# A change to a kernel

A Trainium2 kernel in Tile for eight cores. Each change is traced through the code before it is run; then its result is given, and at the end why.

## The inputs

From the reference program:

~~~python
kernel_name = 'mk_conv_preact_d2_conv_nchw384_r2_940166'
~~~

The reference program's inputs, by name, type and shape, before any split over the cores:

~~~text
x: bfloat16 [32, 192, 56, 56]
L0_conv_weight: bfloat16 [192, 1, 31, 31]
L0_conv_bias_term: bfloat16 [192]
L1_conv_weight_coord: bfloat16 [1, 4, 2]
L1_conv_radius: bfloat16 [1, 4, 1, 1]
L1_conv_weights: bfloat16 [1, 192, 4]
~~~

## The kernel

This version passes the check below.

~~~python
import contextlib
import concourse.bass as bass
from concourse import mybir
from concourse.libnrt import PhysicalAddress, get_dma_mask_from_physical, logical_to_physical_core_id
NARMS = 512
ET = mybir.EngineType
ALU = mybir.AluOpType
ACTF = mybir.ActivationFunctionType
BF = mybir.dt.bfloat16
F32 = mybir.dt.float32
B, H, W = 32, 56, 56
CH = 24
NG, GC = 4, 6
NPAIR = CH // 2
UB = 16
NU = NG * 2
K0, Q0, S0, PAD0 = 31, 16, 72, 40
K1, Q1, S1, PAD1 = 11, 6, 64, 50
L0 = PAD0 + 2 * Q0 * S0 + 64
L1 = PAD1 + 2 * Q1 * S1 + 64
J = W // 2
EPS = 1e-5
NT0 = 6
NX = 5
FREED_INC = 2
NST = 3
def input_shard_spec():
    c8 = ("core_a", "core_b", "hbm")
    return {
        "x": (None, c8, None, None),
        "L0_conv_weight": (c8, None, None, None),
        "L0_conv_bias_term": (c8,),
        "L1_conv_weights": (None, c8, None),
    }
def kernel(tc, ins, outs):
    nc = tc.nc
    out = outs[0]
    x = ins["x"]
    w0, bias, w1 = ins["L0_conv_weight"], ins["L0_conv_bias_term"], ins["L1_conv_weights"]
    wcoord, radius = ins["L1_conv_weight_coord"], ins["L1_conv_radius"]
    f0d = nc.dram_tensor("f0d", [CH, L0], BF, kind="Internal")
    f1d = nc.dram_tensor("f1d", [CH, L1], BF, kind="Internal")
    NR = NPAIR * 2
    yd = [nc.dram_tensor(f"yd{k}", [UB, 2, H, W], BF, kind="Internal") for k in range(NR)]
    xt = x[0:1].tensor
    with (
        tc.sbuf_pool(name="const", bufs=1) as const,
        tc.sbuf_pool(name="t1sp", bufs=4) as t1sp,
        tc.sbuf_pool(name="dif", bufs=3) as dif,
        tc.sbuf_pool(name="x1p", bufs=3) as x1p,
        tc.sbuf_pool(name="mid", bufs=2) as mid,
        tc.sbuf_pool(name="yop", bufs=6) as yop,
        tc.sbuf_pool(name="small", bufs=3) as small,
        tc.tile_pool(name="psm", bufs=1, space=bass.MemoryType.PSUM) as psm,
        tc.tile_pool(name="psc", bufs=2, space=bass.MemoryType.PSUM) as psc,
        tc.tile_pool(name="pss", bufs=2, space=bass.MemoryType.PSUM) as pss,
        tc.sbuf_pool(name="stgp", bufs=1) as stgp,
        contextlib.ExitStack() as late,
    ):
        stage = [stgp.tile([128, 7, H * W // 4], BF, name=f"stage{k}") for k in range(NST)]
        cc = late.enter_context(
            tc.collective(replica_groups=[list(range(8))], shared_outs=[t[:] for t in stage], sems=2 * NR - NST)
        )
        arrived, freed = cc.sems[:NR], cc.sems[NR:]
        late.enter_context(tc.manual_schedule())
        xin = const.tile([128, NX, 3, UB, W], BF, name="xin")
        def load_x(eng, u, b0, nb):
            g, hb = u // 2, u % 2
            for p in range(3):
                for h in range(2):
                    eng.dma_start(
                        out=xin[64 * h : 64 * h + H, u % NX, p, b0 : b0 + nb],
                        in_=bass.AP(
                            xt, (g * GC + 2 * p + h) * H * W + (UB * hb + b0) * CH * H * W,
                            [[W, H], [CH * H * W, nb], [1, W]],
                        ),
                    )
        xnb = [const.tile([128, 3, 2, 2, J + 2, 8], BF, name=f"xnb{k}") for k in range(2)]
        x1nb = [const.tile([128, GC, 2, J + 2, 8], BF, name=f"x1nb{k}") for k in range(2)]
        flat = [t[0:CH].rearrange("p c r j b -> p (c r j b)") for t in x1nb]
        w0s, f1, f0 = flat[0][:, 0 : K0 * K0], flat[0][:, 1024 : 1024 + L1], flat[1][:, 0:L0]
        nc.sync.dma_start(out=w0s, in_=w0.rearrange("c o h w -> c (o h w)"))
        ones = const.tile([128, 3 * UB * W // 16], BF, name="ones")
        nc.vector.memset(ones[:], 1.0)
        load_x(nc.scalar, 0, 0, UB)
        def load_pads(u):
            for h in range(2):
                nc.sync.dma_start(out=xin[64 * h + H : 64 * h + 64, u].rearrange("p a b x -> p (a b x)"), in_=ones[:])
        load_pads(0)
        nc.gpsimd.memset(f0, 0.0)
        nc.gpsimd.memset(f1, 0.0)
        lin = const.tile([4, K1], F32, name="lin")
        nc.gpsimd.iota(lin[:], [[1, K1]], base=0, channel_multiplier=0, allow_small_or_imprecise_dtypes=True)
        nc.vector.tensor_copy(
            f0[:, PAD0 + S0 : PAD0 + 2 * Q0 * S0].rearrange("c (dx t) -> c dx t", t=S0)[:, :, 0:K0],
            w0s.rearrange("c (dy dx) -> c dx dy", dx=K0),
        )
        nc.sync.dma_start(out=f0d[:, :], in_=f0)
        t0r = const.tile([128, NT0, 2 * Q0, S0], BF, name="t0r")
        t0sr = const.tile([128, NT0, Q0, 64], BF, name="t0sr")
        def load_t0(p):
            rows = 64 if p < NT0 else H
            for h in range(2):
                nc.sync.dma_start(
                    out=t0r[64 * h : 64 * h + rows, p % NT0].rearrange("p a b -> p (a b)"),
                    in_=bass.AP(f0d, (2 * p + h) * L0, [[1, rows], [1, 2 * Q0 * S0]]),
                )
        def sum_t0(eng, p):
            tv = t0r[:, p % NT0].rearrange("p (k r) u -> p k r u", r=2)
            eng.tensor_tensor(t0sr[:, p % NT0], tv[:, :, 0, 0:64], tv[:, :, 1, 0:64], ALU.add)
        load_t0(0)
        wc = const.tile([4, 2], BF, name="wc")
        rad = const.tile([4, 1], BF, name="rad")
        w1s = const.tile([4, CH], BF, name="w1s")
        nc.sync.dma_start(out=wc[:], in_=wcoord.rearrange("o p t -> (o p) t"))
        nc.sync.dma_start(out=rad[:], in_=radius.rearrange("o p a b -> (o p) (a b)"))
        with nc.allow_non_contiguous_dma(reason="96 elements"):
            nc.sync.dma_start(out=w1s[:], in_=w1.rearrange("o c p -> (o p) c"))
        n0, n1 = 3 * W, 2 * W
        onesA = const.tile([128, 128], F32, name="onesA")
        onesB = const.tile([128, 128], F32, name="onesB")
        epst = const.tile([128, 1], F32, name="epst")
        nc.gpsimd.memset(epst[:], EPS)
        inv_n = 1.0 / (GC * H * W)
        onesF = const.tile([128, 128], F32, name="onesF")
        for t in (onesA, onesB, onesF):
            nc.gpsimd.memset(t[:], 0.0)
        for h in range(2):
            nc.gpsimd.memset(onesA[64 * h : 64 * h + H, :], n0 * inv_n)
            nc.gpsimd.memset(onesF[64 * h : 64 * h + H, :], W * inv_n)
            nc.gpsimd.memset(onesB[64 * h : 64 * h + H, 64 * h : 64 * h + 64], n1 * inv_n)
        for k in range(2):
            for q in (0, J + 1):
                nc.gpsimd.memset(xnb[k][:, :, :, :, q, :], 0.0)
        fl = const.tile([128, 64], F32, name="fl")
        nc.gpsimd.iota(fl[:], [[1, 64]], base=0, channel_multiplier=1, allow_small_or_imprecise_dtypes=True)
        fa = const.tile([128, 64], F32, name="fa")
        nc.gpsimd.tensor_scalar(fa[:], fl[:], float(H - 1), None, ALU.is_equal)
        nc.gpsimd.tensor_scalar(fl[:], fl[:], float(H - 1 + 64), None, ALU.is_equal)
        flip = const.tile([128, 64], BF, name="flip")
        nc.gpsimd.tensor_tensor(flip[:], fa[:], fl[:], ALU.add)
        flipb = const.tile([128, NPAIR, 64], BF, name="flipb")
        nc.gpsimd.tensor_copy(flipb[:], flip[:].unsqueeze(1).to_broadcast([128, NPAIR, 64]))
        for h in range(2):
            nc.sync.dma_start(
                out=flipb[64 * h + H : 64 * h + H + 1],
                in_=bass.AP(bias[0:1].tensor, h, [[0, 1], [2, NPAIR], [0, 64]]),
            )
        dd_w = None
        def make_f1():
            nonlocal dd_w
            wcf = const.tile([4, 2], F32, name="wcf")
            nc.vector.tensor_copy(wcf[:], wc[:])
            radf = const.tile([4, 1], F32, name="radf")
            nc.vector.tensor_copy(radf[:], rad[:])
            nc.vector.reciprocal(radf[:], radf[:])
            w1f = const.tile([4, CH], F32, name="w1f")
            nc.vector.tensor_copy(w1f[:], w1s[:])
            nc.vector.tensor_scalar(lin[:], lin[:], 2.0 / (K1 - 1), -1.0, ALU.mult, ALU.add)
            d1 = const.tile([4, K1], F32, name="d1")
            d2 = const.tile([4, K1], F32, name="d2")
            for d, k in ((d1, 0), (d2, 1)):
                nc.vector.tensor_scalar(d[:], lin[:], wcf[:, k : k + 1], None, ALU.subtract)
                nc.vector.scalar_tensor_tensor(d[:], d[:], -1.0, d[:], ALU.mult, ALU.max)
            dd = const.tile([4, K1, K1], F32, name="dd")
            nc.vector.tensor_tensor(
                dd[:], d1[:].unsqueeze(2).to_broadcast([4, K1, K1]), d2[:].unsqueeze(1).to_broadcast([4, K1, K1]), ALU.add
            )
            nc.vector.tensor_scalar(dd[:], dd[:], radf[:, 0:1], -1.0, ALU.mult, ALU.mult)
            nc.vector.tensor_scalar(dd[:], dd[:], 1.0, 0.0, ALU.add, ALU.max)
            dd_w = dd, w1f
        def finish_f1():
            dd, w1f = dd_w
            pk = pss.tile([CH, K1 * K1], F32, name="pstat")
            nc.tensor.matmul(pk[:], w1f[:], dd[:].rearrange("p i j -> p (i j)"), start=True, stop=True)
            nc.vector.tensor_copy(
                f1[:, PAD1 + S1 : PAD1 + 2 * Q1 * S1].rearrange("c (dx t) -> c dx t", t=S1)[:, :, 0:K1],
                pk[:].rearrange("c (i j) -> c i j", j=K1),
            )
            nc.sync.dma_start(out=f1d[:, :], in_=f1)
        def bn0(u, st, ms):
            for m in ms:
                nc.vector.bn_stats(
                    out=st[:, 2 * m : 2 * m + 2].rearrange("p b k -> p (b k)"),
                    in_=xin[:, u % NX, :, 2 * m : 2 * m + 2, :].rearrange("p a b x -> p a x b"),
                )
        def bn0_pair(pp, st):
            for m in range(8):
                nc.vector.bn_stats(
                    out=st[:, pp, 2 * m : 2 * m + 2].rearrange("p b k -> p (b k)"),
                    in_=xin[:, 0, pp, 2 * m : 2 * m + 2, :].rearrange("p b x -> p x b"),
                )
        def bn1(x1, pp, st):
            for m in range(4):
                nc.vector.bn_stats(
                    out=st[:, pp, 2 * m : 2 * m + 2].rearrange("p b k -> p (b k)"),
                    in_=x1[:, 2 * pp : 2 * pp + 2, :, :, 2 * m : 2 * m + 2].rearrange("p c j r b -> p c (j r) b"),
                )
        def pre(st, n, tag):
            q = small.tile(list(st.shape[:-1]), F32, name="q" + tag)
            ix = (slice(None),) * (len(st.shape) - 1)
            nc.vector.tensor_tensor(q[:], st[ix + (1,)], st[ix + (1,)], ALU.mult)
            nc.vector.scalar_tensor_tensor(st[ix + (2,)], st[ix + (2,)], 1.0 / n, q[:], ALU.mult, ALU.add)
        def stat_mm(ones_t, parts, nb):
            ps = pss.tile([128, nb, 2], F32, name="pstat")
            for k, v in enumerate(parts):
                nc.tensor.matmul(ps[:], ones_t[:], v, start=(k == 0), stop=(k == len(parts) - 1))
            return ps
        def post1(ps, nb, tag):
            mv = small.tile([128, nb, 2], F32, name="mv" + tag)
            nc.vector.tensor_copy(mv[:], ps[:])
            var = small.tile([128, nb], F32, name="var" + tag)
            nc.vector.scalar_tensor_tensor(var[:], mv[:, :, 0], -1.0, mv[:, :, 0], ALU.mult, ALU.mult)
            nc.vector.tensor_tensor(var[:], mv[:, :, 1], var[:], ALU.add)
            nc.vector.tensor_scalar(var[:], var[:], 0.0, None, ALU.max)
            nc.scalar.activation(var[:], var[:], ACTF.Sqrt, bias=epst[:, 0:1])
            return mv, var
        def post2(mv, var, nb, tag):
            nc.vector.reciprocal(var[:], var[:])
            nb_t = small.tile([128, nb], F32, name="nb" + tag)
            nc.vector.scalar_tensor_tensor(nb_t[:], mv[:, :, 0], -1.0, var[:], ALU.mult, ALU.mult)
            return var, nb_t
        def norm_op(eng, o, i, sc, b):
            rstd, nb_t = sc
            if eng == "act":
                nc.scalar.activation(o, i, ACTF.Identity, scale=rstd[:, b : b + 1], bias=nb_t[:, b : b + 1])
            else:
                e = nc.vector if eng == "dve" else nc.gpsimd
                e.tensor_scalar(o, i, rstd[:, b : b + 1], nb_t[:, b : b + 1], ALU.mult, ALU.add)
        def norm0_op(eng, u, b, sc):
            norm_op(
                eng, xnb[u % 2][:, :, :, b // 8, 1 : J + 1, b % 8].rearrange("p a r j -> p a j r"),
                xin[:, u % NX, :, b, :].rearrange("p a (j r) -> p a j r", r=2), sc, b,
            )
        def norm1_op(eng, u, b, sc):
            norm_op(
                eng, x1nb[u % 2][:, :, :, 1 : J + 1, b].rearrange("p c r j -> p c j r"), x1s[u][:, :, :, :, b], sc, b
            )
        def mm_set(ps, taps, weight, rhs, started):
            for m, (k, lo, hi) in enumerate(taps):
                for i in range(2):
                    for j in range(2):
                        nc.tensor.matmul(
                            ps[64 * j : 64 * j + 64, i, lo:hi], weight(i, j, k), rhs(i, j, lo + k, hi + k),
                            start=(m == 0 and not started), stop=(m == len(taps) - 1), skip_group_check=True,
                        )
        def tap_list(kmin, kmax, zmin, zmax):
            order = [0] + [k for k in range(kmin, kmax + 1) if k]
            return [(k, max(0, zmin - k), min(J, zmax + 1 - k)) for k in order]
        R = lambda i: slice(64 * i, 64 * i + H)
        class StepA:
            def __init__(self, k):
                self.k, self.u, self.pp = k, k // 3, k % 3
                self.p = 3 * (self.u // 2) + self.pp
                self.q = Q0
            def diffs(self):
                xn = xnb[self.u % 2]
                e, o = xn[:, self.pp, 0], xn[:, self.pp, 1]
                self.dA = dif.tile([128, 2, J, 8], BF, name="dA")
                nc.vector.tensor_tensor(self.dA[:], e[:, :, 1 : J + 1], o[:, :, 1 : J + 1], ALU.subtract)
                self.dC = dif.tile([128, 2, J + 1, 8], BF, name="dC")
                nc.vector.tensor_tensor(self.dC[:], e[:, :, 1 : J + 2], o[:, :, 0 : J + 1], ALU.subtract)
            def res(self, i, j):
                rows = slice(64 * i, 64 * i + H + 1)
                v = xin[rows, self.u % NX, self.pp, 8 * j : 8 * j + 8, :]
                return flipb[rows, self.p], v.rearrange("p b (j r) -> p r j b", r=2)
            def wt(self, i, j, k):
                return t0r[R(i), self.p % NT0, k, 0:64]
            def ws(self, i, j, k):
                return t0sr[R(i), self.p % NT0, k]
            def od(self, i, j, a, b):
                return xnb[self.u % 2][R(i), self.pp, 1, j, 1 + a : 1 + b]
            def outv(self, r):
                return x1s[self.u][:, 2 * self.pp : 2 * self.pp + 2, :, r, :]
        class StepB(StepA):
            def __init__(self, k):
                super().__init__(k)
                self.q = Q1
            def diffs(self):
                xn = x1nb[self.u % 2]
                cs = slice(2 * self.pp, 2 * self.pp + 2)
                self.dA = dif.tile([128, 2, J, 8], BF, name="dA")
                nc.vector.tensor_tensor(self.dA[:], xn[:, cs, 0, 1 : J + 1], xn[:, cs, 1, 1 : J + 1], ALU.subtract)
                self.dC = dif.tile([128, 2, J + 1, 8], BF, name="dC")
                nc.vector.tensor_tensor(self.dC[:], xn[:, cs, 0, 1 : J + 2], xn[:, cs, 1, 0 : J + 1], ALU.subtract)
            def res(self, i, j):
                return flip[R(i)], x1s[self.u][R(i), 2 * self.pp + j].rearrange("p j r b -> p r j b")
            def wt(self, i, j, k):
                return t1[R(i), 2 * self.p + j, k]
            def ws(self, i, j, k):
                return t1s[self.p][R(i), j, k]
            def od(self, i, j, a, b):
                return x1nb[self.u % 2][R(i), 2 * self.pp + j, 1, 1 + a : 1 + b]
            def outv(self, r):
                return self.yo[:].rearrange("p (i b) (j r) -> p r i j b", i=2, r=2)[:, r]
        def mm_M(s):
            h = s.q // 2
            s.M = psm.tile([128, 2, 64, 8], F32, name="accm")
            mm_set(s.M, tap_list(-h, s.q - h - 1, 0, J - 1), lambda i, j, k: s.ws(i, j, k + h), s.od, False)
        def mm_E(s):
            h = s.q // 2
            s.EO = psc.tile([128, 2, 64, 8], F32, name="acc")
            for i in range(2):
                for j in range(2):
                    w, r = s.res(i, j)
                    nc.tensor.matmul(
                        s.EO[64 * j : 64 * j + 64, i, 0 : 2 * J].rearrange("p (r j) b -> p r j b", r=2), w, r,
                        start=True, stop=False, skip_group_check=True,
                    )
            mm_set(s.EO, tap_list(1 - h, s.q - h - 1, 0, J - 1),
                   lambda i, j, k: s.wt(i, j, 2 * (k + h)), lambda i, j, a, b: s.dA[R(i), j, a:b], True)
        def mm_O(s):
            h = s.q // 2
            mm_set(s.EO[:, :, J : 2 * J], tap_list(-h, s.q - h - 1, -1, J - 1),
                   lambda i, j, k: s.wt(i, j, 2 * (k + h) + 1), lambda i, j, a, b: s.dC[R(i), j, 1 + a : 1 + b], True)
        def evac_M(s):
            s.ms = mid.tile([128, 2, J, 8], F32, name="ms")
            nc.scalar.activation(s.ms[:], s.M[:, :, 0:J], ACTF.Copy)
        def evac(s, r):
            nc.vector.tensor_tensor(s.outv(r), s.EO[:, :, r * J : (r + 1) * J], s.ms[:], ALU.add)
        def copies(k):
            late = {0: [], NR - 5: [NR - 6, NR - 5], NR - 4: [], NR - 2: [], NR - 1: [NR - 3, NR - 2, NR - 1]}
            return [StepB(c) for c in late.get(k, [k - 1])]
        def gather(s):
            k, p, hb, yo = s.k, s.p, s.u % 2, s.yo
            b0 = UB * hb
            st = stage[k % NST]
            for arm in tc.SwitchCoreId([ET.Pool, ET.SP], n=NARMS):
                r = arm.logical % 8
                l0 = arm.logical - r
                def link(a, b):
                    pa, pb = (logical_to_physical_core_id(l0 + q, arm.node_id_4) for q in (a, b))
                    t = PhysicalAddress.from_phys(pb, node_id=arm.pa.node_id)
                    m = get_dma_mask_from_physical(pa, pb)
                    return dict(pid=t.pnc, routing_id=t.rid, dma_engine_mask=m), m.bit_count()
                if r == 0:
                    if k == 0:
                        cc.wait_entry_barrier(synchronizes=[])
                    for h in range(2):
                        nc.sync.dma_start(
                            out=out[b0 : b0 + UB, 2 * p + h].rearrange("b y x -> y b x"), in_=yo[64 * h : 64 * h + H]
                        )
                    if k >= NST:
                        cc.wait_inc(freed[k - NST], FREED_INC, block_collective=True)
                    if k >= NST - 1 and k + 1 < NR:
                        f = k + 1 - NST
                        cc.remote_sem_update_broadcast(freed[f], release=[stage[f % NST][:]])
                    for c in copies(k):
                        sc = stage[c.k % NST]
                        cc.wait_inc(arrived[c.k], sum(link(q, 0)[1] for q in range(1, 8)), acquire=[sc[:]])
                        for q in range(1, 8):
                            nc.sync.dma_start(
                                out=bass.AP(
                                    out[0:1].tensor, (UB * (c.u % 2) * 8 * CH + CH * q + 2 * c.p) * H * W,
                                    [[8 * CH * H * W, UB], [H * W // 4, 8], [1, H * W // 4]],
                                ),
                                in_=sc[:, q - 1],
                            )
                else:
                    for h in range(2):
                        nc.sync.dma_start(
                            out=yd[k][:, h].rearrange("b y x -> y b x"), in_=yo[64 * h : 64 * h + H]
                        )
                    if k >= NST:
                        cc.wait_inc(freed[k - NST], FREED_INC, block_collective=True)
                    cc.remote_dma(
                        st[:, r - 1],
                        yd[k][:].rearrange("b c (q y) x -> (b c q) (y x)", q=4),
                        remote_sem=arrived[k], **link(r, 0)[0],
                    )
        LAG = 5
        def bn0_plan(s):
            lo, hi = range(4), range(4, 8)
            first = {0: [(1, range(8))], 1: [], 2: [(2, lo)], 3: [(2, hi)], 4: [(3, lo)], 5: [(3, hi)]}
            if s.k in first:
                return first[s.k]
            return [(s.u + 2, (lo, hi)[s.pp])] if s.u + 2 < NU and s.pp < 2 else []
        x1s, st0, st1, sc0, sc1, t1s = {}, {}, {}, {}, {}, {}
        def new_st0(u):
            st0[u] = small.tile([128, UB, 3], F32, name="st0")
        def mm_st0(u):
            return stat_mm(onesA, [st0[u][:, :, 1:3]], UB)
        def mm_st1(u):
            return stat_mm(onesB, [st1[u][:, pp, :, 1:3] for pp in range(3)], 8)
        sum_t0(nc.gpsimd, 0)
        stf = small.tile([128, 3, UB, 3], F32, name="stf")
        psf = pss.tile([128, UB, 2], F32, name="pstat")
        for pp in range(3):
            bn0_pair(pp, stf)
            pre(stf[:, pp], W, "f")
            nc.tensor.matmul(psf[:], onesF[:], stf[:, pp, :, 1:3], start=(pp == 0), stop=(pp == 2))
        sc0[0] = post2(*post1(psf, UB, "0"), UB, "0")
        for b in range(UB):
            norm0_op("act" if b % 5 < 2 else "dve", 0, b, sc0[0])
        load_x(nc.sync, 1, 0, UB)
        load_pads(1)
        for p in (1, 2):
            load_t0(p)
            sum_t0(nc.gpsimd, p)
        seq = [StepA(k) for k in range(LAG)]
        for k in range(LAG, 3 * NU):
            seq += [StepB(k - LAG), StepA(k)]
        last = 3 * NU - 1
        seq += [StepB(k) for k in range(3 * NU - LAG, 3 * NU)]
        seq = seq[:-10] + [StepB(k) if b else StepA(k) for b, k in (
            (0, last - 2), (1, last - 6), (0, last - 1), (1, last - 5), (1, last - 4), (0, last),
            (1, last - 3), (1, last - 2), (1, last - 1), (1, last))]
        isA = lambda s: type(s) is StepA
        seq[0].diffs()
        make_f1()
        t1 = const.tile([128, CH, 2 * Q1, S1], BF, name="t1")
        load_x(nc.sync, 2, 0, UB)
        load_pads(2)
        def load_rest():
            for k in range(2):
                for q in (0, J + 1):
                    nc.gpsimd.memset(x1nb[k][:, :, :, q, :], 0.0)
            load_t0(3)
            load_x(nc.sync, 3, 0, UB)
            load_pads(3)
            load_t1(0)
            load_t0(4)
            load_t0(5)
            load_x(nc.sync, 4, 0, UB)
            load_pads(4)
            load_t1(GC)
        def load_t1(c0):
            for h in range(2):
                nc.sync.dma_start(
                    out=t1[64 * h : 64 * h + 64, c0 : c0 + GC].rearrange("p c a b -> p c (a b)"),
                    in_=bass.AP(f1d, c0 * L1, [[1, 64], [L1, GC], [1, 2 * Q1 * S1]]),
                )
        def sum_t1(p):
            if p in t1s or p >= NPAIR:
                return
            t1s[p] = t1sp.tile([128, 2, Q1, S1], BF, name="t1s")
            tv = t1[:, 2 * p : 2 * p + 2].rearrange("p c (k r) u -> p c k r u", r=2)
            for j in range(2):
                nc.gpsimd.tensor_tensor(t1s[p][:, j], tv[:, j, :, 0], tv[:, j, :, 1], ALU.add)
        act_q = []
        dve_q = []
        ready_mm, ready_post = [], []
        def run_q(cap):
            while act_q and cap > 0:
                cap -= act_q[0][2]
                act_q.pop(0)[3]()
        def stat0(u):
            def f1():
                mv, var = post1(mm_st0(u), UB, "0")
                def f2():
                    sc0[u] = post2(mv, var, UB, "0")
                    nd = 3 if u in (1, 2) else 0
                    for b in range(nd):
                        dve_q.append(lambda b=b: norm0_op("dve", u, b, sc0[u]))
                    for b in range(nd, UB):
                        act_q.append((0, u, 0.42, lambda b=b: norm0_op("act", u, b, sc0[u])))
                return f2
            return f1
        def stat1(u):
            def f1():
                mv, var = post1(mm_st1(u), 8, "1")
                def f2():
                    sc1[u] = post2(mv, var, 8, "1")
                    nd = 5 if u == NU - 1 else 2
                    if u == NU - 1:
                        nd -= 1
                        norm1_op("pool", u, nd, sc1[u])
                    for b in range(nd):
                        dve_q.append(lambda b=b: norm1_op("dve", u, b, sc1[u]))
                    act_q[:0] = [
                        (1, u, 0.56, lambda b=b: norm1_op("act", u, b, sc1[u])) for b in range(nd + (u == NU - 1), 8)
                    ]
                return f2
            return f1
        act_late = False
        n_fin = len(seq) - 4
        pend_gather = []
        later = [(2 * LAG + 1 + 2 * i, lambda c0=c0: load_t1(c0)) for i, c0 in enumerate((2 * GC, 3 * GC))]
        for n, s in enumerate(seq):
            nxt = seq[n + 1] if n + 1 < len(seq) else None
            mm_M(s)
            evac_M(s)
            soon = bool(act_q) and act_q[0][0] == 1
            run_q(3.4 if soon else (1.6 if act_late else 2.6) if isA(s) else 1.6)
            act_late = soon
            new_mm = []
            if isA(s):
                if s.pp == 0:
                    x1s[s.u] = x1p.tile([128, GC, J, 2, 8], BF, name="x1")
                    st1[s.u] = small.tile([128, 3, 8, 3], F32, name="st1")
                for u, m in bn0_plan(s):
                    if u not in st0:
                        new_st0(u)
                    bn0(u, st0[u], m)
                    if 7 in m:
                        pre(st0[u], n0, "0")
                        new_mm.append(stat0(u))
            else:
                s.yo = yop.tile([128, UB, W], BF, name="yo")
            mm_E(s)
            posts, ready_post = ready_post, []
            if isA(s):
                for f in ready_mm:
                    ready_post.append(f())
                ready_mm = []
            ready_mm += new_mm
            def flush_dve():
                while dve_q:
                    dve_q.pop(0)()
            def next_diffs():
                if nxt and nxt.pp == 0:
                    kind = 0 if isA(nxt) else 1
                    while any(t[0] == kind and t[1] == nxt.u for t in act_q):
                        act_q.pop(0)[3]()
                    flush_dve()
                if nxt:
                    nxt.diffs()
            if n != n_fin:
                next_diffs()
            for f in posts:
                f()
            flush_dve()
            if n == 1:
                run_q(5.5)
            mm_O(s)
            if n == n_fin:
                ready_post = [f() for f in ready_mm]
                ready_mm = []
            evac(s, 0)
            evac(s, 1)
            for f in ready_post:
                f()
            ready_post = []
            if n == n_fin:
                next_diffs()
            for t in pend_gather:
                gather(t)
            pend_gather = []
            for m, f in [t for t in later if t[0] == n]:
                f()
            if n == 0:
                finish_f1()
                load_rest()
                for f in ready_mm:
                    ready_post.append(f())
                ready_mm = []
            if isA(s):
                bn1(x1s[s.u], s.pp, st1[s.u])
                if s.pp == 2:
                    pre(st1[s.u], n1, "1")
                    ready_mm.append(stat1(s.u))
                if s.u % 2 == 1 and s.p + NT0 < NPAIR:
                    load_t0(s.p + NT0)
                    later.append((n + 4, lambda p=s.p + NT0: sum_t0(nc.gpsimd, p)))
                if s.u == 0:
                    sum_t0(nc.gpsimd, s.p + 3)
                if s.u == 1 or s.u == 0:
                    sum_t1(s.p)
                if s.pp == 2 and s.u + NX < NU:
                    load_x(nc.sync, s.u + NX, 0, UB)
            else:
                pend_gather.append(s)
                if s.u % 2 == 1:
                    sum_t1(s.p + 3)
        for t in pend_gather:
            gather(t)
~~~

## The check

Each version is built for the chip and then run in the instruction-level simulator with its race detector on. The run must end, and the outputs must be finite and agree with the reference within bounds. A version can fail by a data race, a semaphore race, a deadlock, NaN or inf, wrong values, a read of memory that it has not written, or a refusal by the build. The simulator fills memory that was never written with NaN and refuses most reads of bytes that still belong to an earlier tile. Tile gives a tile its slot at its first write; tiles of one tag take their slots in the order in which the code first writes them, while other ready work may be reordered; a deadlock over slots is found when the kernel is built.

## Change 1, to the kernel above

~~~diff
--- before.py
+++ after.py
@@ -2,7 +2,7 @@
 import concourse.bass as bass
 from concourse import mybir
 from concourse.libnrt import PhysicalAddress, get_dma_mask_from_physical, logical_to_physical_core_id
-NARMS = 512
+NARMS = 128
 ET = mybir.EngineType
 ALU = mybir.AluOpType
 ACTF = mybir.ActivationFunctionType
@@ -375,6 +375,13 @@
             if s.k in first:
                 return first[s.k]
             return [(s.u + 2, (lo, hi)[s.pp])] if s.u + 2 < NU and s.pp < 2 else []
+        def keep_warm(n):
+            t = psm.tile([128, 2, 64, 8], F32, name="accm")
+            for _ in range(n):
+                nc.tensor.matmul(
+                    t[:, 0, 0:56].rearrange("p a b -> p (a b)"), ones[:, 0:128],
+                    xin[:, 0, 0, 0:8, :].rearrange("p b x -> p (b x)"), start=True, stop=True, skip_group_check=True,
+                )
         x1s, st0, st1, sc0, sc1, t1s = {}, {}, {}, {}, {}, {}
         def new_st0(u):
             st0[u] = small.tile([128, UB, 3], F32, name="st0")
@@ -389,6 +396,7 @@
             bn0_pair(pp, stf)
             pre(stf[:, pp], W, "f")
             nc.tensor.matmul(psf[:], onesF[:], stf[:, pp, :, 1:3], start=(pp == 0), stop=(pp == 2))
+            keep_warm((4, 4, 14)[pp])
         sc0[0] = post2(*post1(psf, UB, "0"), UB, "0")
         for b in range(UB):
             norm0_op("act" if b % 5 < 2 else "dve", 0, b, sc0[0])
@@ -407,7 +415,6 @@
             (1, last - 3), (1, last - 2), (1, last - 1), (1, last))]
         isA = lambda s: type(s) is StepA
         seq[0].diffs()
-        make_f1()
         t1 = const.tile([128, CH, 2 * Q1, S1], BF, name="t1")
         load_x(nc.sync, 2, 0, UB)
         load_pads(2)
@@ -415,7 +422,6 @@
             for k in range(2):
                 for q in (0, J + 1):
                     nc.gpsimd.memset(x1nb[k][:, :, :, q, :], 0.0)
-            load_t0(3)
             load_x(nc.sync, 3, 0, UB)
             load_pads(3)
             load_t1(0)
@@ -520,12 +526,15 @@
             for f in posts:
                 f()
             flush_dve()
+            if n == 0:
+                make_f1()
             if n == 1:
                 run_q(5.5)
             mm_O(s)
             if n == n_fin:
                 ready_post = [f() for f in ready_mm]
                 ready_mm = []
+                keep_warm(14)
             evac(s, 0)
             evac(s, 1)
             for f in ready_post:
@@ -538,9 +547,11 @@
             pend_gather = []
             for m, f in [t for t in later if t[0] == n]:
                 f()
-            if n == 0:
+            if n == 1:
                 finish_f1()
                 load_rest()
+            if n == 0:
+                load_t0(3)
                 for f in ready_mm:
                     ready_post.append(f())
                 ready_mm = []
~~~

### Trace

1. Hunks in order.
   - `NARMS` goes from 512 to 128, the arm count of `tc.SwitchCoreId`.
   - `keep_warm(n)` is added: a `psm` tile of tag `accm`, written by matmuls that read `ones` and `xin` slot 0.
   - `keep_warm((4, 4, 14)[pp])` is called between the `psf` matmuls.
   - `make_f1()` leaves the prologue.
   - `load_t0(3)` leaves `load_rest`.
   - `make_f1()` enters step n = 0, after `flush_dve()`.
   - `keep_warm(14)` enters step `n_fin`, before the evacuations.
   - `finish_f1()` and `load_rest()` move from n = 0 to n = 1. The block at n = 0 keeps the `ready_mm` drain and gains `load_t0(3)`.

2. `NARMS`. `arm.logical % 8` gives the role and `l0 = arm.logical - r` the group base. 128 arms give 16 whole groups of eight, equal to the 16 chips × 8 cores of one node. Whether the launched ids all fall below 128 depends on the part of `SwitchCoreId` that is not printed. Nothing printed shows an eight-core run needing more, so no fault is drawn from this line.

3. `keep_warm` shapes. `ones` is `[128, 3*16*56//16]` = [128, 168], so `ones[:, 0:128]` is a legal 128-column stationary operand. The moving view is 8 × 56 = 448 bf16 columns, contiguous. The output `t[:, 0, 0:56]` is 56 × 8 = 448 fp32 = 1792 bytes from the start of a 2 KiB bank. The Trainium skill's PSUM page limits a matmul output to one bank of 512 fp32, which holds. Both inputs are bf16.

4. Are all 128 rows of `xin` slot 0 written before the first `keep_warm`? `load_x(nc.scalar, 0, 0, UB)` writes rows 0–55 and 64–119. `load_pads(0)` writes 56–63 and 120–127: each half has 8 rows × 2688 = 21504 elements, and `ones[:]` holds 128 × 168 = 21504. Both calls precede it in the code, and `ones` has its memset before them. At `n_fin` slot 0 holds unit 5 over the same pads. The contents are finite and the result is never read.

5. PSUM space and slots. `accm` is 2 × 64 × 8 × 4 = 4096 bytes, two banks at bufs=1. `acc` takes 2 × 2 = 4 banks and `pstat` 2 × 1 = 2, for 8 in all; the new tile shares tag `accm` and adds none. In the prologue its tiles follow one another, then `mm_M` of n = 0 takes the slot. At `n_fin` the slot's previous tile is `s.M`, whose only reader `evac_M(s)` was issued earlier in that step, so the slot comes free without needing anything behind `keep_warm`. No cycle arises.

6. Does `keep_warm` break the open `psf` group (start at pp = 0, stop at pp = 2)? Per the same PSUM page, `first_mm` clears bits in the bank its output touches only. `psf` lies in a `pss` bank, `accm` in `psm` banks. The sums survive.

7. `make_f1` at n = 0. It reads `wc`, `rad`, `w1s` and `lin`, all written in the prologue, and sets `dd_w` through `nonlocal`. `finish_f1` unpacks `dd_w` at n = 1, after it. The order holds.

8. `finish_f1` at n = 1 writes `f1`, a view of `x1nb[0]`, columns 1024 to 1024 + 882 = 1906 of 2880. Could `norm1_op` have written `x1nb[0]` by then? `stat1(0)` is appended only when `s.pp == 2`, at n = 2, and the first StepB is `seq[5]`. So no. The edge memsets in `load_rest` follow the `f1d` store in the code, as a tracked write after read.

9. `load_t0(3)` at n = 0. The later line `sum_t0(nc.gpsimd, s.p + 3)` at n = 0 sums pair 3, and `load_t0(3)` stands above it in the same step, reading `f0d`, long since stored. At n = 1 `sum_t0(4)` follows `load_t0(4)` inside `load_rest`; at n = 2 `sum_t0(5)` follows `load_t0(5)`. This closes: the author kept pair 3 back at n = 0 for that reader.

10. `load_rest` also holds `load_t1(0)` and `load_t1(GC)`. Which reader of `t1` comes first? The end of the step body has `if s.u == 1 or s.u == 0: sum_t1(s.p)`. At n = 0, `s = StepA(0)`: k = 0, u = 0, pp = 0, p = 0. So `sum_t1(0)` runs at n = 0.

11. Its body: `if p in t1s or p >= NPAIR: return` does not return, since `t1s` is empty. It makes `t1s[0]` and issues two `nc.gpsimd.tensor_tensor(t1s[p][:, j], tv[:, j, :, 0], tv[:, j, :, 1], ALU.add)`, where `tv` is `t1[:, 0:2]`.

12. Who wrote `t1[:, 0:2]` by then? `t1` is created by `const.tile([128, CH, 2 * Q1, S1], ...)` without a memset. Its only writer is `load_t1`. The calls are `load_t1(0)` and `load_t1(GC)` in `load_rest`, now under `if n == 1`, and the two in `later`, at n = 2·5+1 = 11 and 13, for channels 12 and 18. Before the change `load_rest()` ran at n = 0 above the `sum_t1` line. Now no write of any byte of `t1` precedes the read in the code.

13. Could dependency tracking move the load ahead of the read? It orders accesses by the code: the later `load_t1(0)` becomes a write after read, held behind the sum. Reordering cannot give the read its data. The chain from `f1d` does not exist at n = 0 either, since `finish_f1` also comes at n = 1.

14. Does a later call repair `t1s[0]`? At n = 3 (u = 1, p = 0) `sum_t1(0)` meets `p in t1s` and returns. StepB(0) would use the bad `t1s[0]` through `ws`. Trips n = 1 and n = 2 read channels 2–3 and 4–5 after `load_t1(0)` and are sound.

15. Weighing. The pool add at n = 0 reads `t1` before any write to it, on every core and every schedule; in fact the tile has not yet had the first write that gives it a slot. A NaN in the outputs would only be a consequence, and a refusal during build would be another face of the same read. The other moves close, and `NARMS` stays open without evidence against it. The forecast is a read of memory never written.

Verdict before the run: it reads memory that it has not written, or goes out of bounds (chance of passing: 4 in 100).

### Result

The version read memory that it had not written, or went out of bounds.

~~~text
concourse.bass_interp.WorkerFailure: Worker process crashed during simulation: 1 (exit code 1), 2 (exit code 1), 3 (exit code 1), 4 (exit code 1), 5 (exit code 1), 6 (exit code 1), 7 (exit code 1), 8 (exit code 1)
Worker 1 raised RuntimeError: Attempt to read data for sbuf tensor t1_304 (id: 38) accessed memory that's uninitialized
(The other workers' errors are in this exception's `raised`, and on stderr.)
~~~

## Why change 1 failed

Another version passed the same check. Against the failing version:

~~~diff
--- before.py
+++ after.py
@@ -2,7 +2,7 @@
 import concourse.bass as bass
 from concourse import mybir
 from concourse.libnrt import PhysicalAddress, get_dma_mask_from_physical, logical_to_physical_core_id
-NARMS = 128
+NARMS = 512
 ET = mybir.EngineType
 ALU = mybir.AluOpType
 ACTF = mybir.ActivationFunctionType
@@ -415,6 +415,7 @@
             (1, last - 3), (1, last - 2), (1, last - 1), (1, last))]
         isA = lambda s: type(s) is StepA
         seq[0].diffs()
+        make_f1()
         t1 = const.tile([128, CH, 2 * Q1, S1], BF, name="t1")
         load_x(nc.sync, 2, 0, UB)
         load_pads(2)
@@ -422,6 +423,7 @@
             for k in range(2):
                 for q in (0, J + 1):
                     nc.gpsimd.memset(x1nb[k][:, :, :, q, :], 0.0)
+            load_t0(3)
             load_x(nc.sync, 3, 0, UB)
             load_pads(3)
             load_t1(0)
@@ -526,8 +528,6 @@
             for f in posts:
                 f()
             flush_dve()
-            if n == 0:
-                make_f1()
             if n == 1:
                 run_q(5.5)
             mm_O(s)
@@ -547,11 +547,9 @@
             pend_gather = []
             for m, f in [t for t in later if t[0] == n]:
                 f()
-            if n == 1:
+            if n == 0:
                 finish_f1()
                 load_rest()
-            if n == 0:
-                load_t0(3)
                 for f in ready_mm:
                     ready_post.append(f())
                 ready_mm = []
~~~

The rule that decides comes from the message and the check: the simulator refuses most reads of memory nothing has written, and the message shows that it refuses this one.

`t1 = const.tile([128, CH, 2 * Q1, S1], ...)` has no memset; its only writer is `load_t1`. In the failing version the first calls, `load_t1(0)` and `load_t1(GC)`, sit in `load_rest()` under `if n == 1:`, the others at n = 11 and 13. But at n = 0, `s` is StepA(0) with u = 0 and p = 0, and `if s.u == 1 or s.u == 0: sum_t1(s.p)` runs `sum_t1(0)`. Its `nc.gpsimd.tensor_tensor(t1s[p][:, j], tv[:, j, :, 0], ...)` reads channels 0–1 of `t1` one trip early. A load traced later can only become a write after that read. The message names `t1_304` and not the instruction, but this Pool add is the only read of `t1` that the code places before a load of the channels it reads.

In the passing kernel `finish_f1()` and `load_rest()` stand under `if n == 0:`, above the `sum_t1` line. The repair restores that, which cures the order. Moving `make_f1()` and `load_t0(3)` back is not needed for it.

A chip would be harmed too: `t1s[0]` would hold sums of leftover SBUF bytes. `if p in t1s ...: return` stops any redo, and `ws` feeds them to `mm_M` for pair 0 in units 0 and 1 (not run).

The trace in hindsight. The forecast was right. Steps 10 to 12 decided it: `sum_t1(0)` at n = 0 against a first `load_t1` at n = 1. Recounted: L1 = 50 + 768 + 64 = 882, ending at 1906 of 2880; the `ones` tile is 168 wide and 21504 elements match; the banks are 2 + 4 + 2 = 8; the late loads fall at n = 11 and 13. Step 1 is loose: the third `keep_warm` call, of 14, follows the closing `psf` matmul and does not stand between two, but nothing rests on that. Step 2 rested on the unprinted `SwitchCoreId`, and the result leaves the 128 arms open, because the read fails before any gather. The `keep_warm` doubts of steps 3 to 6 are settled for the simulator, since the passing version keeps those calls. No second fault was named.

To carry over. When a block of loads moves to a later trip of an unrolled loop, list every reader of each buffer it fills, including helpers called at the end of the earlier trip, and check that each still comes after its load in the code.
